# A change to a kernel

A Trainium2 kernel in Tile for eight cores. Each change is traced through the code before it is run; then its result is given, and at the end why.

## The inputs

From the reference program:

~~~python
kernel_name = 'mk_seq_postln_d1_jaxref_r4_e854fa'
~~~

The reference program's inputs, by name, type and shape, before any split over the cores:

~~~text
L0_attn_hidden_states: bfloat16 [2, 2048, 256]
L0_attn_Wq: bfloat16 [256, 256]
L0_attn_bq: bfloat16 [256]
L0_attn_Wk: bfloat16 [256, 256]
L0_attn_bk: bfloat16 [256]
L0_attn_Wv: bfloat16 [256, 256]
L0_attn_bv: bfloat16 [256]
L0_ffn_W_r: bfloat16 [256, 256]
L0_ffn_W_k: bfloat16 [256, 256]
L0_ffn_W_v: bfloat16 [256, 256]
L0_ffn_mu_r: bfloat16 [256]
L0_ffn_mu_k: bfloat16 [256]
~~~

## The kernel

This version passes the check below. Lines that stand in the diff are not repeated here, as marked.

~~~python
import contextlib
import numpy as np
import ml_dtypes
import concourse.bass as bass
import concourse.tile as tile
from concourse import mybir
BF = mybir.dt.bfloat16
F32 = mybir.dt.float32
ACT = mybir.ActivationFunctionType
ALU = mybir.AluOpType
GROUPS = [list(range(8))]
S = 2048
D = 256
NA = 386
def input_shard_spec():
    return {"L0_attn_hidden_states": ("core_a", None, None)}
def _rope():
    inv = np.power(np.float32(10000.0), np.float32(-2.0) * np.arange(8, dtype=np.float32) / np.float32(16.0))
    ang = np.arange(S, dtype=np.float32)[:, None] * inv[None, :].astype(np.float32)
    cos, sin = np.repeat(np.cos(ang), 2, axis=1).T, np.repeat(np.sin(ang), 2, axis=1).T
    sgn = np.where(np.arange(16) % 2 == 0, -1.0, 1.0)[:, None]
    slot = np.concatenate([cos, sin * sgn], axis=0)
    return np.tile(slot, (4, 1)).astype(np.float32)
def _tables():
    tab = _rope()
    tabe = np.zeros((4, 128, 2), np.float32)
    mask = np.ones((4, 2, 1), np.float32)
    for c in range(4):
        tabe[c] = tab[:, np.array([512 * c + 127, (512 * c - 1) % S])]
    mask[0, 1, 0] = 0.0
    m = np.arange(128)
    ident = np.eye(128, dtype=np.float32)
    dup = ((m[:, None] // 32 == m[None, :] // 32) & (m[:, None] % 16 == m[None, :] % 16)).astype(np.float32)
    return tab, tabe, mask, np.concatenate([ident, dup], axis=1)
def kernel(tc, ins, outs):
    nc = tc.nc
    x = ins["L0_attn_hidden_states"]
    out = outs[0]
    bf = ml_dtypes.bfloat16
    tab_np, tabe_np, mask_np, const_np = _tables()
    tab_d = nc.inline_tensor(tab_np.astype(bf), name="ropetab")
    tabe_d = nc.inline_tensor(tabe_np.astype(bf), name="ropeext")
    mask_d = nc.inline_tensor(mask_np, name="maskx")
    const_d = nc.inline_tensor(const_np.astype(bf), name="constm")
# ... lines 45 to 51 stand in the diff
        ps_mi = st.enter_context(tc.psum_pool(name="ps_mi", bufs=1))
        pid = nc.sync.partition_id()
        xs = [cp.tile([128, 4, D], BF, name=f"xs{s}") for s in range(4)]
        tab = [cp.tile([128, 512], BF, name=f"tab{s}") for s in range(4)]
        wq = cp.tile([128, 2, D], BF, name="wq")
        wkk = cp.tile([128, 2, D], BF, name="wkk")
        wv = cp.tile([128, 2, D], BF, name="wv")
        const = cp.tile([128, 256], BF, name="const")
        brow = cp.tile([1, 2, 256], BF, name="brow")
        tabe = cp.tile([128, 2], BF, name="tabe")
        maskx = cp.tile([2, 1], F32, name="maskx")
        xe = cp.tile([2, D], BF, name="xe")
# ... lines 64 to 92 stand in the diff
        one = cp.tile([1, 1], BF, name="one")
        eps = cp.tile([128, 1], F32, name="eps")
        vaug = cp.tile([128, 16, 16, 32], BF, name="vaug")
        wst = {n: cp.tile([128, 2, 4, 128], BF, name="wst" + n) for n in "kq"}
        bst = cp.tile([1, 2, 4, 128], BF, name="bst")
        bcol = cp.tile([128, 8], F32, name="bcol")
        xT = [cp.tile([128, 2, 512], BF, name=f"xT{s}") for s in range(4)]
        xeT = cp.tile([128, 2, 2], BF, name="xeT")
        KT = [[cp.tile([128, 512], BF, name=f"KT{g}{s}") for s in range(4)] for g in range(4)]
        QTA = [cp.tile([128, NA], BF, name=f"QTA{g}") for g in range(4)]
        QTB = cp.tile([128, 4, 128], BF, name="QTB")
        xbv = cp.tile([128, 4, D], F32, name="xbv")
        xbve = cp.tile([2, D], F32, name="xbve")
        mv1 = cp.tile([128, 4, 2], F32, name="mv1")
        rs1 = cp.tile([128, 4], F32, name="rs1")
# ... lines 108 to 128 stand in the diff
        for n in ("W_r", "W_k", "W_v"):
            nc.gpsimd.dma_start(out=wf[n][:], in_=ins["L0_ffn_" + n].rearrange("(h p) d -> p h d", p=128))
# ... lines 131 to 249 stand in the diff
            rd = wk.tile([128, 16], F32, tag="rd", name="rd")
            nc.vector.reciprocal(out=rd[:r, :], in_=v[:, :, 16])
            t = wk.tile([128, 16, 16], F32, tag=f"hh{idx}", name=f"hh{idx}", bufs=1)
            hh[idx] = t
# ... lines 254 to 268 stand in the diff
                scalar2=rs1[:r, idx : idx + 1],
# ... lines 270 to 338 stand in the diff
        eB = cp.tile([128, 8, D], BF, name="eB")
        def gather(src, dst):
            with tc.collective(replica_groups=GROUPS, shared_outs=[dst], sems=1) as cc:
                (recv,) = cc.sems
# ... lines 343 to 368 stand in the diff
                        sc[:, b, u * n : u * n + n],
                        lhsT=KT[g][s][p, t * 128 : t * 128 + 128],
                        rhs=QTA[g][p, :] if blk == "A" else QTB[p, g, :],
                        start=True,
# ... lines 373 to 401 stand in the diff
                    stop=k == 15,
# ... lines 403 to 462 stand in the diff
                    nc.tensor.matmul(
# ... lines 464 to 530 stand in the diff
~~~

## The check

Each version is built for the chip and then run in the instruction-level simulator with its race detector on. The run must end, and the outputs must be finite and agree with the reference within bounds. A version can fail by a data race, a semaphore race, a deadlock, NaN or inf, wrong values, a read of memory that it has not written, or a refusal by the build. The simulator fills memory that was never written with NaN and refuses most reads of bytes that still belong to an earlier tile. Tile gives a tile its slot at its first write; tiles of one tag take their slots in the order in which the code first writes them, while other ready work may be reordered; a deadlock over slots is found when the kernel is built.

## Change 1, to the kernel above

~~~diff
--- before.py
+++ after.py
@@ -45,7 +45,7 @@
     PE, AC, DV = mybir.EngineType.PE, mybir.EngineType.Activation, mybir.EngineType.DVE
     with contextlib.ExitStack() as st:
         cp = st.enter_context(tc.sbuf_pool(name="cp", bufs=1))
-        pp = st.enter_context(tc.sbuf_pool(name="pp", bufs=5))
+        pp = st.enter_context(tc.sbuf_pool(name="pp", bufs=8))
         wk = st.enter_context(tc.sbuf_pool(name="wk", bufs=2))
         ps_sc = st.enter_context(tc.psum_pool(name="ps_sc", bufs=2))
         ps_av = st.enter_context(tc.psum_pool(name="ps_av", bufs=1))
@@ -64,29 +64,32 @@
         bvb = cp.tile([128, D], BF, name="bvb")
         mu = cp.tile([128, 2, 2], BF, name="mu")
         wf = {n: cp.tile([128, 2, D], BF, name=n) for n in ("W_r", "W_k", "W_v")}
-        offs = [nc.sync.snap(((pid + s) % 4) * 512) for s in range(4)]
+        off0 = nc.sync.snap((pid % 4) * 512)
+        nc.scalar.dma_start(out=const[:], in_=const_d[:, :])
+        nc.scalar.dma_start(out=wq[:], in_=ins["L0_attn_Wq"].rearrange("(h p) d -> p h d", p=128))
+        nc.scalar.dma_start(out=wkk[:], in_=ins["L0_attn_Wk"].rearrange("(h p) d -> p h d", p=128))
+        nc.gpsimd.dma_start(out=brow[:, 0, :], in_=ins["L0_attn_bq"][None, :])
+        nc.gpsimd.dma_start(out=brow[:, 1, :], in_=ins["L0_attn_bk"][None, :])
+        nc.scalar.preload_act_table_set("natural_log_exp_and_others")
+        nc.sync.dma_start(out=xs[0][:, 0, :], in_=x[0][bass.ds(off0, 128), :])
+        nc.sync.dma_start(out=tab[0][:], in_=tab_d[:, bass.ds(off0, 512)])
+        nc.sync.dma_start(
+            out=xs[0][:, 1:4, :], in_=x[0][bass.ds(off0 + 128, 384), :].rearrange("(t p) d -> p t d", p=128)
+        )
+        offs = [off0] + [nc.sync.snap(((pid + s) % 4) * 512) for s in range(1, 4)]
+        c4 = nc.sync.snap(pid % 4)
         def load_slab(s):
             nc.sync.dma_start(
                 out=xs[s][:], in_=x[0][bass.ds(offs[s], 512), :].rearrange("(t p) d -> p t d", p=128)
             )
-        def load_tab(s):
             nc.sync.dma_start(out=tab[s][:], in_=tab_d[:, bass.ds(offs[s], 512)])
-        nc.scalar.dma_start(out=const[:], in_=const_d[:, :])
-        nc.scalar.dma_start(out=wq[:], in_=ins["L0_attn_Wq"].rearrange("(h p) d -> p h d", p=128))
-        nc.scalar.dma_start(out=wkk[:], in_=ins["L0_attn_Wk"].rearrange("(h p) d -> p h d", p=128))
-        nc.scalar.dma_start(out=brow[:, 0, :], in_=ins["L0_attn_bq"][None, :])
-        nc.scalar.dma_start(out=brow[:, 1, :], in_=ins["L0_attn_bk"][None, :])
-        nc.scalar.preload_act_table_set("natural_log_exp_and_others")
-        load_slab(0)
-        c4 = nc.sync.snap(pid % 4)
         nc.sync.dma_start(out=xe[0:1, :], in_=x[0][bass.ds(offs[0] + 127, 1), :])
         nc.sync.dma_start(out=xe[1:2, :], in_=x[0][bass.ds(offs[3] + 511, 1), :])
-        load_tab(0)
         nc.sync.dma_start(out=tabe[:], in_=tabe_d[bass.ds(c4, 1), :, :].rearrange("o p f -> (o p) f"))
-        nc.scalar.dma_start(out=wv[:], in_=ins["L0_attn_Wv"].rearrange("(h p) d -> p h d", p=128))
-        for s in range(1, 4):
-            load_slab(s)
-            load_tab(s)
+        load_slab(1)
+        nc.sync.dma_start(out=wv[:], in_=ins["L0_attn_Wv"].rearrange("(h p) d -> p h d", p=128))
+        load_slab(2)
+        load_slab(3)
         nc.sync.dma_start(out=maskx[:], in_=mask_d[bass.ds(c4, 1), :, :].rearrange("o p f -> (o p) f"))
         ident = const[:, 0:128]
         dup = const[:, 128:256]
@@ -108,21 +111,32 @@
         mv2 = cp.tile([128, 3, 2], F32, name="mv2")
         rs2 = cp.tile([128, 3], F32, name="rs2")
         def stack(src, dst, eng):
-            eng.tensor_copy(out=dst[:, :, 0:16], in_=src)
-            s2 = src.rearrange("p a (i two) -> p a i two", two=2)
-            d2 = dst[:, :, 16:32].rearrange("p a (i two) -> p a i two", two=2)
-            eng.tensor_copy(out=d2[:, :, :, 0], in_=s2[:, :, :, 1])
-            eng.tensor_copy(out=d2[:, :, :, 1], in_=s2[:, :, :, 0])
-        def stack_w(n, w, eng):
-            stack(
-                w[:].rearrange("p h (a e) -> p (h a) e", e=16),
-                wst[n][:].rearrange("p h g (a e) -> p (h g a) e", e=32),
-                eng,
-            )
-        stack_w("k", wkk, nc.gpsimd)
+            eng.tensor_copy(out=dst[..., 0:16], in_=src)
+            nd = len(src.shape)
+            pat = "p a (i two) -> p a i two" if nd == 3 else "p b a (i two) -> p b a i two"
+            s2 = src.rearrange(pat, two=2)
+            d2 = dst[..., 16:32].rearrange(pat, two=2)
+            eng.tensor_copy(out=d2[..., 0], in_=s2[..., 1])
+            eng.tensor_copy(out=d2[..., 1], in_=s2[..., 0])
+        def stack_w(n, w, eng, g0, g1):
+            for h in range(2) if g1 - g0 > 1 else (slice(0, 2),):
+                s = w[:, h, 64 * g0 : 64 * g1]
+                d = wst[n][:, h, g0:g1, :]
+                if isinstance(h, slice):
+                    stack(
+                        s.rearrange("p h (a e) -> p h a e", e=16),
+                        d.rearrange("p h g (a e) -> p h (g a) e", e=32),
+                        eng,
+                    )
+                else:
+                    stack(
+                        s.rearrange("p (a e) -> p a e", e=16), d.rearrange("p g (a e) -> p (g a) e", e=32), eng
+                    )
         nc.gpsimd.memset(vaug[:, 0:4, :, 16:32], 1.0)
         nc.gpsimd.memset(vaug[:, 4:16, :, 16:32], 1.0)
         nc.gpsimd.memset(mv1[:], 1.0)
+        stack_w("q", wq, nc.gpsimd, 1, 4)
+        stack_w("k", wkk, nc.gpsimd, 1, 4)
         nc.gpsimd.dma_start(out=bvb[:], in_=ins["L0_attn_bv"][None, :].to_broadcast([128, D]))
         for i, n in enumerate(("mu_r", "mu_k")):
             nc.gpsimd.dma_start(out=mu[:, i, :], in_=ins["L0_ffn_" + n].rearrange("(h p) -> p h", p=128))
@@ -131,119 +145,137 @@
         for t in (1, 2, 3, 0):
             nc.gpsimd.tensor_add(out=xbv[:, t, :], in0=xs[0][:, t, :], in1=bvb[:])
         nc.gpsimd.tensor_add(out=xbve[:], in0=xe[:], in1=bvb[0:2, :])
-        def transpose_slab(s):
-            ps = ps_mi.tile([128, 2, 512], BF, tag="mi", name="tps")
+        mib = ps_mi.tile([128, 2, 256], F32, tag="mi", name="mib")
+        turn = [0]
+        def mi(shape, dt, name):
+            v = mib[:, turn[0], :]
+            turn[0] ^= 1
+            if dt == BF:
+                v = v.bitcast(BF)
+            n = int(np.prod(shape[1:]))
+            v = v[:, 0:n]
+            return v if len(shape) == 2 else v.rearrange("p (a b) -> p a b", a=shape[1])
+        def transpose_slab(s, h):
+            ps = mi([128, 512], BF, "tps")
             for t in range(4):
-                for h in range(2):
-                    nc.tensor.transpose(
-                        ps[:, h, 128 * t : 128 * t + 128], xs[s][:, t, h * 128 : (h + 1) * 128], ident
-                    )
-            nc.vector.tensor_copy(out=xT[s][:], in_=ps[:])
-        def proj_k(g, s, pool=None, tag="mi"):
-            ps = (pool or ps_mi).tile([128, 512], F32, tag=tag, name="kps")
-            for h in range(2):
-                nc.tensor.matmul(ps[:], lhsT=wst["k"][:, h, g, :], rhs=xT[s][:, h, :], start=h == 0, stop=h == 1)
+                nc.tensor.transpose(
+                    ps[:, 128 * t : 128 * t + 128], xs[s][:, t, h * 128 : (h + 1) * 128], ident
+                )
+            nc.vector.tensor_copy(out=xT[s][:, h, :], in_=ps)
+        def proj_k(g, s, lo, hi):
+            ps = mi([128, hi - lo], F32, "kps")
+            for h in range(2):
+                nc.tensor.matmul(
+                    ps, lhsT=wst["k"][:, h, g, :], rhs=xT[s][:, h, lo:hi], start=h == 0, stop=h == 1
+                )
             nc.vector.scalar_tensor_tensor(
-                out=KT[g][s][:], in0=ps[:], scalar=bcol[:, 4 + g : 5 + g], in1=tab[s][:], op0=ALU.add, op1=ALU.mult
+                out=KT[g][s][:, lo:hi],
+                in0=ps,
+                scalar=bcol[:, 4 + g : 5 + g],
+                in1=tab[s][:, lo:hi],
+                op0=ALU.add,
+                op1=ALU.mult,
             )
         qtmp = {}
-        def proj_qa1(g, pool=None, tag="mi"):
-            ps = (pool or ps_mi).tile([128, NA], F32, tag=tag, name="qps")
-            for rhs, lo, n in ((xT[0], 0, 384), (xeT, 384, 2)):
+        def q_first(g, parts, key):
+            n = sum(p[1] for p in parts)
+            ps = mi([128, n], F32, "qps")
+            t = wk.tile([128, n], BF, tag=f"qt{key}", name="qtmp")
+            qtmp[g, key] = t
+            lo = 0
+            for rhs, m, tb in parts:
                 for h in range(2):
-                    r = rhs[:, h, 128:512] if n == 384 else rhs[:, h, :]
                     nc.tensor.matmul(
-                        ps[:, lo : lo + n], lhsT=wst["q"][:, h, g, :], rhs=r, start=h == 0, stop=h == 1
+                        ps[:, lo : lo + m], lhsT=wst["q"][:, h, g, :], rhs=rhs(h), start=h == 0, stop=h == 1
                     )
-            t = wk.tile([128, NA], BF, tag="qtmp", name="qtmp")
-            qtmp[g] = t
-            for lo, n, tb in ((0, 384, tab[0][:, 128:512]), (384, 2, tabe[:])):
+                lo += m
+            lo = 0
+            for rhs, m, tb in parts:
                 nc.vector.scalar_tensor_tensor(
-                    out=t[:, lo : lo + n],
-                    in0=ps[:, lo : lo + n],
+                    out=t[:, lo : lo + m],
+                    in0=ps[:, lo : lo + m],
                     scalar=bcol[:, g : g + 1],
                     in1=tb,
                     op0=ALU.add,
                     op1=ALU.mult,
                 )
-        def proj_qa2(g, pool=None, tag="mi", eng=None):
-            ps = (pool or ps_mi).tile([128, NA], F32, tag=tag, name="qps2")
-            nc.tensor.matmul(ps[:], lhsT=dup, rhs=qtmp[g][:], start=True, stop=True)
+                lo += m
+        def q_second(g, key, dst, eng=None):
+            t = qtmp[g, key]
+            ps = mi([128, t.shape[1]], F32, "qps2")
+            nc.tensor.matmul(ps, lhsT=dup, rhs=t[:], start=True, stop=True)
             if eng is nc.scalar:
-                nc.scalar.copy(out=QTA[g][:], in_=ps[:])
+                nc.scalar.copy(out=dst, in_=ps)
             else:
-                nc.vector.tensor_copy(out=QTA[g][:], in_=ps[:])
-        def proj_qb1():
-            ps = ps_mi.tile([128, 4, 128], F32, tag="mi", name="qbps")
-            for g in range(4):
-                for h in range(2):
-                    nc.tensor.matmul(
-                        ps[:, g, :], lhsT=wst["q"][:, h, g, :], rhs=xT[0][:, h, 0:128], start=h == 0, stop=h == 1
-                    )
-            t = wk.tile([128, 4, 128], BF, tag="qbtmp", name="qbtmp", bufs=1)
-            qtmp["B"] = t
-            for g in range(4):
-                nc.vector.scalar_tensor_tensor(
-                    out=t[:, g, :],
-                    in0=ps[:, g, :],
-                    scalar=bcol[:, g : g + 1],
-                    in1=tab[0][:, 0:128],
-                    op0=ALU.add,
-                    op1=ALU.mult,
-                )
-        def proj_qb2():
-            ps = ps_mi.tile([128, 512], F32, tag="mi", name="qbps2")
-            nc.tensor.matmul(ps[:], lhsT=dup, rhs=qtmp["B"][:].rearrange("p g n -> p (g n)"), start=True, stop=True)
-            nc.vector.tensor_copy(out=QTB[:].rearrange("p g n -> p (g n)"), in_=ps[:])
-        def proj_v(t2):
-            ps = ps_mi.tile([128, 2, 256], F32, tag="mi", name="vps")
-            for i in range(2):
-                s, t = divmod(2 * t2 + i, 4)
-                for h in range(2):
-                    nc.tensor.matmul(
-                        ps[:, i, :],
-                        lhsT=xT[s][:, h, t * 128 : t * 128 + 128],
-                        rhs=wv[:, h, :],
-                        start=h == 0,
-                        stop=h == 1,
-                    )
-            nc.vector.tensor_copy(
-                out=vaug[:, 2 * t2 : 2 * t2 + 2, :, 0:16], in_=ps[:].rearrange("p i (a e) -> p i a e", e=16)
-            )
+                nc.vector.tensor_copy(out=dst, in_=ps)
+        def qa1(g, i):
+            if i == 0:
+                q_first(g, [(lambda h: xT[0][:, h, 128:320], 192, tab[0][:, 128:320])], 0)
+            else:
+                q_first(
+                    g,
+                    [(lambda h: xT[0][:, h, 320:512], 192, tab[0][:, 320:512]), (lambda h: xeT[:, h, :], 2, tabe[:])],
+                    1,
+                )
+        def qa2(g, i, eng=None):
+            q_second(g, i, QTA[g][:, 0:192] if i == 0 else QTA[g][:, 192:NA], eng)
+        def qb1(g):
+            q_first(g, [(lambda h: xT[0][:, h, 0:128], 128, tab[0][:, 0:128])], "B")
+        def qb2(g, eng=None):
+            q_second(g, "B", QTB[:, g, :], eng)
+        vdone = set()
+        def proj_v(k):
+            s, t = divmod(k, 4)
+            ps = mi([128, 256], F32, "vps")
+            for h in range(2):
+                nc.tensor.matmul(
+                    ps, lhsT=xT[s][:, h, t * 128 : t * 128 + 128], rhs=wv[:, h, :], start=h == 0, stop=h == 1
+                )
+            nc.vector.tensor_copy(out=vaug[:, k, :, 0:16], in_=ps.rearrange("p (a e) -> p a e", e=16))
+            vdone.add(k)
         wT = {}
-        def ffn_weights(n, i):
-            ps = ps_mi.tile([128, 2, 256], BF, tag="mi", name="wps")
-            for ch in range(2):
-                for dh in range(2):
-                    nc.tensor.transpose(
-                        ps[:, ch, dh * 128 : dh * 128 + 128], wf[n][:, dh, ch * 128 : ch * 128 + 128], ident
-                    )
-            t = cp.tile([128, 2, 256], BF, name=n + "T")
-            nc.vector.tensor_copy(out=t[:], in_=ps[:])
+        wtmp = {}
+        def ffn_weights(n, i, ch):
+            ps = mi([128, 256], BF, "wps")
+            for dh in range(2):
+                nc.tensor.transpose(
+                    ps[:, dh * 128 : dh * 128 + 128], wf[n][:, dh, ch * 128 : ch * 128 + 128], ident
+                )
+            if ch == 0:
+                wtmp[n] = cp.tile([128, 2, 256], BF, name=n + "T")
+            t = wtmp[n]
+            nc.vector.tensor_copy(out=t[:, ch, :], in_=ps)
             if i is None:
                 wT[n] = t
                 return
-            cur = cp.tile([128, 2, 256], BF, name=n + "cur")
-            prv = cp.tile([128, 2, 256], BF, name=n + "prv")
-            muf = cp.tile([128, 2], F32, name=n + "mu")
-            muc = cp.tile([128, 2], F32, name=n + "muc")
-            nc.gpsimd.tensor_copy(out=muf[:], in_=mu[:, i, :])
-            nc.gpsimd.tensor_scalar(out=muc[:], in0=mu[:, i, :], scalar1=-1.0, scalar2=1.0, op0=ALU.mult, op1=ALU.add)
-            for ch in range(2):
-                for o, m in ((cur, muf), (prv, muc)):
-                    nc.gpsimd.tensor_scalar(
-                        out=o[:, ch, :], in0=t[:, ch, :], scalar1=m[:, ch : ch + 1], scalar2=None, op0=ALU.mult
-                    )
-            wT[n] = (cur, prv)
+            if ch == 0:
+                muf = cp.tile([128, 2], F32, name=n + "mu")
+                muc = cp.tile([128, 2], F32, name=n + "muc")
+                nc.gpsimd.tensor_copy(out=muf[:], in_=mu[:, i, :])
+                nc.gpsimd.tensor_scalar(
+                    out=muc[:], in0=mu[:, i, :], scalar1=-1.0, scalar2=1.0, op0=ALU.mult, op1=ALU.add
+                )
+                wT[n] = (
+                    cp.tile([128, 2, 256], BF, name=n + "cur"),
+                    cp.tile([128, 2, 256], BF, name=n + "prv"),
+                    muf,
+                    muc,
+                )
+            cur, prv, muf, muc = wT[n]
+            for o, m in ((cur, muf), (prv, muc)):
+                nc.gpsimd.tensor_scalar(
+                    out=o[:, ch, :], in0=t[:, ch, :], scalar1=m[:, ch : ch + 1], scalar2=None, op0=ALU.mult
+                )
         ctxT = {}
         hh = {}
         x1s = {}
         x1T = {"A": cp.tile([128, 2, 385], BF, name="x1TA"), "B": cp.tile([128, 2, 129], BF, name="x1TB")}
-        def rstd(dst, var):
+        def ln_var(dst, var):
             nc.scalar.activation(out=dst, in_=var, func=ACT.Ln, bias=eps[: dst.shape[0], :])
+        def ln_rs(dst):
             nc.scalar.activation(out=dst, in_=dst, func=ACT.Exp, scale=-0.5)
-        def pa(lo, r, idx, resid):
-            ps = ps_mi.tile([128, 4, 128], BF, tag="mi", name="cps")
+        def pa_t(lo, r, idx):
+            ps = mi([128, 4, 128], BF, "cps")
             for g in range(4):
                 nc.tensor.transpose(ps[:r, g, :], ctxT["A", g][:, lo : lo + r], ident)
             v = ps[:r].rearrange("p g (a e) -> p (g a) e", e=32)
@@ -254,15 +286,18 @@
             nc.vector.tensor_tensor(
                 out=t[:r], in0=v[:, :, 0:16], in1=rd[:r, :].unsqueeze(2).to_broadcast([r, 16, 16]), op=ALU.mult
             )
-            h2 = t[:r].rearrange("p a e -> p (a e)")
-            nc.vector.tensor_tensor(out=h2, in0=h2, in1=resid, op=ALU.add)
+        def pa_add(idx, r, resid, eng):
+            h2 = hh[idx][:r].rearrange("p a e -> p (a e)")
+            eng.tensor_tensor(out=h2, in0=h2, in1=resid, op=ALU.add)
+        def pa_bn(idx, r):
+            h2 = hh[idx][:r].rearrange("p a e -> p (a e)")
             bn = wk.tile([128, 6], F32, tag="bn", name="bn")
             nc.vector.bn_stats(out=bn[:r, :], in_=h2)
             nc.vector.bn_aggr(out=mv1[:r, idx, :], in_=bn[:r, :])
-        def norm1(idx, r):
+        def norm1(idx, r, eng):
             x1 = wk.tile([128, D], BF, tag=f"x1{idx}", name=f"x1{idx}", bufs=1)
             x1s[idx] = x1
-            nc.vector.tensor_scalar(
+            eng.tensor_scalar(
                 out=x1[:r, :],
                 in0=hh[idx][:r].rearrange("p a e -> p (a e)"),
                 scalar1=mv1[:r, idx, 0:1],
@@ -270,69 +305,74 @@
                 op0=ALU.subtract,
                 op1=ALU.mult,
             )
-            return x1
+        def norm_ext():
+            norm1(3, 2, nc.vector)
+            x1 = x1s[3]
+            nc.vector.tensor_scalar(out=x1[0:2, :], in0=x1[0:2, :], scalar1=maskx[:], scalar2=None, op0=ALU.mult)
         def px_ext():
-            x1 = norm1(3, 2)
-            nc.vector.tensor_scalar(out=x1[0:2, :], in0=x1[0:2, :], scalar1=maskx[:], scalar2=None, op0=ALU.mult)
-            ps = ps_mi.tile([128, 2, 2], BF, tag="mi", name="xps")
+            x1 = x1s[3]
+            ps = mi([128, 2, 2], BF, "xps")
             for h in range(2):
                 nc.tensor.transpose(ps[:, h, :], x1[0:2, h * 128 : h * 128 + 128], ident[0:2, 0:2])
             nc.vector.tensor_copy(out=x1T["A"][:, :, 0:1], in_=ps[:, :, 0:1])
             nc.vector.tensor_copy(out=x1T["B"][:, :, 0:1], in_=ps[:, :, 1:2])
-        def px(j):
-            x1 = norm1(j, 128)
-            ps = ps_mi.tile([128, 2, 128], BF, tag="mi", name="xps")
+        def px(blk, j, x1):
+            ps = mi([128, 2, 128], BF, "xps")
             for h in range(2):
                 nc.tensor.transpose(ps[:, h, :], x1[:, h * 128 : h * 128 + 128], ident)
-            nc.vector.tensor_copy(out=x1T["A"][:, :, 1 + 128 * j : 129 + 128 * j], in_=ps[:])
+            nc.vector.tensor_copy(out=x1T[blk][:, :, 1 + 128 * j : 129 + 128 * j], in_=ps)
         def mixed(blk, j, n):
             xt = x1T[blk]
             return [(wT[n][0], h, xt[:, h, 1 + 128 * j : 129 + 128 * j]) for h in range(2)] + [
                 (wT[n][1], h, xt[:, h, 128 * j : 128 * j + 128]) for h in range(2)
             ]
-        rps, es, kas, ys = {}, {}, {}, {}
-        def r_mm(blk, j, pool=None, tag="mi"):
-            ps = (pool or ps_mi).tile([128, 256], F32, tag=tag, name="rps")
+        rps, es, kps, krs, kas, ys = {}, {}, {}, {}, {}, {}
+        def r_mm(blk, j):
+            ps = mi([128, 256], F32, "rps")
             for i, (w, h, a) in enumerate(mixed(blk, j, "W_r")):
-                nc.tensor.matmul(ps[:], lhsT=a, rhs=w[:, h, :], start=i == 0, stop=i == 3)
+                nc.tensor.matmul(ps, lhsT=a, rhs=w[:, h, :], start=i == 0, stop=i == 3)
             rps[blk, j] = ps
         def r_exp(blk, j):
-            e = wk.tile([128, D], F32, tag="e", name="e")
-            nc.scalar.activation(out=e[:], in_=rps[blk, j][:], func=ACT.Exp, scale=-1.0)
+            e = wk.tile([128, D], F32, tag=f"e{j}", name="e", bufs=1)
+            nc.scalar.activation(out=e[:], in_=rps[blk, j], func=ACT.Exp, scale=-1.0)
             es[blk, j] = e
-        def r_rec(blk, j):
+        def r_add(blk, j, eng):
             e = es[blk, j]
-            nc.vector.tensor_scalar(out=e[:], in0=e[:], scalar1=1e30, scalar2=1.0, op0=ALU.min, op1=ALU.add)
-            nc.vector.reciprocal(out=e[:], in_=e[:])
-        def k_mm(blk, j, pool=None, tag="mi", eng=None):
-            ps = (pool or ps_mi).tile([128, 2, 128], F32, tag=tag, name="kps2")
+            eng.tensor_scalar(out=e[:], in0=e[:], scalar1=1e30, scalar2=1.0, op0=ALU.min, op1=ALU.add)
+        def r_rec(blk, j, i):
+            e = es[blk, j][:, 128 * i : 128 * i + 128]
+            nc.vector.reciprocal(out=e, in_=e)
+        def k_mm(blk, j):
+            ps = mi([128, 2, 128], F32, "kps2")
             for dh in range(2):
                 for i, (w, h, a) in enumerate(mixed(blk, j, "W_k")):
                     nc.tensor.matmul(
                         ps[:, dh, :], lhsT=w[:, h, dh * 128 : dh * 128 + 128], rhs=a, start=i == 0, stop=i == 3
                     )
-            kr = wk.tile([128, 2, 128], BF, tag="kr", name="kr")
-            ka = wk.tile([128, 2, 128], BF, tag="ka", name="ka")
-            if eng is nc.scalar:
-                nc.scalar.activation(out=kr[:], in_=ps[:], func=ACT.Relu)
-                nc.scalar.activation(out=ka[:], in_=kr[:], func=ACT.Square)
-            else:
-                nc.vector.tensor_scalar(out=kr[:], in0=ps[:], scalar1=0.0, scalar2=None, op0=ALU.max)
-                nc.vector.tensor_tensor(out=ka[:], in0=kr[:], in1=kr[:], op=ALU.mult)
+            kr = wk.tile([128, 2, 128], BF, tag=f"kr{j}", name="kr", bufs=1)
+            nc.vector.tensor_scalar(out=kr[:], in0=ps, scalar1=0.0, scalar2=None, op0=ALU.max)
+            krs[blk, j] = kr
+        def k_sq(blk, j, eng):
+            ka = wk.tile([128, 2, 128], BF, tag=f"ka{j}", name="ka", bufs=1)
+            kr = krs[blk, j]
+            eng.tensor_tensor(out=ka[:], in0=kr[:], in1=kr[:], op=ALU.mult)
             kas[blk, j] = ka
-        def v_mm(blk, j, x1, mv):
-            ps = ps_mi.tile([128, 256], F32, tag="mi", name="vps2")
-            for h in range(2):
-                nc.tensor.matmul(ps[:], lhsT=kas[blk, j][:, h, :], rhs=wT["W_v"][:, h, :], start=h == 0, stop=h == 1)
+        def v_mm(blk, j):
+            ps = mi([128, 256], F32, "vps2")
+            for h in range(2):
+                nc.tensor.matmul(ps, lhsT=kas[blk, j][:, h, :], rhs=wT["W_v"][:, h, :], start=h == 0, stop=h == 1)
             y = wk.tile([128, D], F32, tag=f"y{blk}{j}", name=f"y{blk}{j}", bufs=1)
             ys[blk, j] = y
-            nc.vector.tensor_tensor(out=y[:], in0=ps[:], in1=es[blk, j][:], op=ALU.mult)
-            nc.vector.tensor_tensor(out=y[:], in0=y[:], in1=x1[:], op=ALU.add)
+            nc.vector.tensor_tensor(out=y[:], in0=ps, in1=es[blk, j][:], op=ALU.mult)
+        def y_add(blk, j, x1, eng):
+            y = ys[blk, j]
+            eng.tensor_tensor(out=y[:], in0=y[:], in1=x1[:], op=ALU.add)
+        def y_bn(blk, j, mv):
             bn = wk.tile([128, 6], F32, tag="bn", name="bn")
-            nc.vector.bn_stats(out=bn[:], in_=y[:])
+            nc.vector.bn_stats(out=bn[:], in_=ys[blk, j][:])
             nc.vector.bn_aggr(out=mv, in_=bn[:])
-        def final_norm(dst, y, mv, rs):
-            nc.vector.tensor_scalar(out=dst, in0=y[:], scalar1=mv, scalar2=rs, op0=ALU.subtract, op1=ALU.mult)
+        def final_norm(dst, y, mv, rs, eng):
+            eng.tensor_scalar(out=dst, in0=y[:], scalar1=mv, scalar2=rs, op0=ALU.subtract, op1=ALU.mult)
         yA = cp.tile([128, 3, D], BF, name="yA")
         yB = cp.tile([128, D], BF, name="yB")
         eA = cp.tile([128, 8, 3, D], BF, name="eA")
@@ -343,26 +383,29 @@
                 inc = cc.remote_dma_broadcast_einops(dst, src, remote_sem=recv, repeat="R p f -> S p R f")
                 cc.wait_inc(recv, inc, acquire=[dst])
         ov = out.rearrange("b (c t p) d -> p (b c) t d", c=4, t=4, p=128)
-        groups = []
-        for blk, n in (("A", NA), ("B", 128)):
-            per = 512 // n
-            banks = [
-                [(blk, g, k, h) for k in range(k0, k0 + per)]
-                for g in range(4)
-                for k0 in range(0, 16, per)
-                for h in range(4)
-            ]
-            for i in range(0, len(banks), 3):
-                groups.append((blk, n, banks[i : i + 3]))
-        n_a = sum(1 for g in groups if g[0] == "A")
-        scs, pts, av = {}, {}, {}
+        W = {"A": NA, "B": 128}
+        first = [("B", 0, 1 + i // 4, i % 4) for i in range(12)]
+        groups = [[[("B", 0, 0, h) for h in range(4)]], [first[b::3] for b in range(3)]]
+        banks = [[("A", g, k, h)] for g in range(4) for k in range(16) for h in range(4)]
+        a_end = 2 + (len(banks) - 1) // 3
+        banks += [
+            [("B", g, k, h) for k in range(k0, k0 + 4)]
+            for g in range(4)
+            for k0 in range(4 if g == 0 else 0, 16, 4)
+            for h in range(4)
+        ]
+        groups += [banks[i : i + 3] for i in range(0, len(banks), 3)]
+        scs, pts, avs = {}, {}, {}
+        avB = []
         def scores(i):
-            blk, n, banks = groups[i]
             sc = ps_sc.tile([128, 3, 512], F32, tag="sc", name="sc")
             scs[i] = sc
-            for u in range(len(banks[0])):
-                for b, units in enumerate(banks):
-                    _, g, k, h = units[u]
+            for u in range(4):
+                for b, units in enumerate(groups[i]):
+                    if u >= len(units):
+                        continue
+                    blk, g, k, h = units[u]
+                    n = W[blk]
                     p = slice(32 * h, 32 * h + 32)
                     s, t = divmod(k, 4)
                     nc.tensor.matmul(
@@ -373,29 +416,44 @@
                         stop=True,
                     )
         def expo(i):
-            blk, n, banks = groups[i]
-            w = len(banks[0]) * n
-            pt = pp.tile([128, 3, w], BF, tag="pt", name="pt")
+            if i < 2:
+                pt = cp.tile([128, 3, 512], BF, name=f"ptx{i}")
+            else:
+                pt = pp.tile([128, 3, 512], BF, tag="pt", name="pt")
             pts[i] = pt
-            nb = len(banks)
-            nc.scalar.activation(out=pt[:, 0:nb, :], in_=scs[i][:, 0:nb, 0:w], func=ACT.Exp, scale=0.25)
+            b = 0
+            while b < len(groups[i]):
+                w = len(groups[i][b]) * W[groups[i][b][0][0]]
+                e = b
+                while e < len(groups[i]) and len(groups[i][e]) * W[groups[i][e][0][0]] == w:
+                    e += 1
+                nc.scalar.activation(out=pt[:, b:e, 0:w], in_=scs[i][:, b:e, 0:w], func=ACT.Exp, scale=0.25)
+                b = e
         pend = []
-        def av_burst(i, flush=False):
-            if i is not None:
-                blk, n, banks = groups[i]
-                for u in range(len(banks[0])):
-                    for b, units in enumerate(banks):
-                        pend.append((units[u], i, b, u, n))
+        def av_add(i):
+            for u in range(4):
+                for b, units in enumerate(groups[i]):
+                    if u < len(units):
+                        pend.append((units[u], i, b, u))
+            pend.sort(key=lambda q: q[0][:2])
+        def av_burst(cap=99):
             if not pend:
                 return
-            pend.sort(key=lambda q: q[0][:2])
             cur = pend[0][0][:2]
-            while pend and pend[0][0][:2] == cur:
-                (blk, g, k, h), gi, b, u, n = pend.pop(0)
-                if (blk, g) not in av:
-                    av[blk, g] = ps_av.tile([128, n], F32, tag="av", name="av")
+            if cur[0] == "B" and ("A", 3) not in ctxT:
+                return
+            while pend and cap and pend[0][0][:2] == cur and pend[0][0][2] in vdone:
+                (blk, g, k, h), gi, b, u = pend.pop(0)
+                cap -= 1
+                n = W[blk]
+                if blk == "A" and (blk, g) not in avs:
+                    avs[blk, g] = ps_av.tile([128, n], F32, tag="av", name="av")
+                if blk == "B":
+                    if not avB:
+                        avB.append(ps_av.tile([128, 4, 128], F32, tag="av", name="avB"))
+                    avs[blk, g] = avB[0][:, g, :]
                 nc.tensor.matmul(
-                    av[blk, g][32 * h : 32 * h + 32, :],
+                    avs[blk, g][32 * h : 32 * h + 32, :],
                     lhsT=vaug[:, k, 4 * g + h, :],
                     rhs=pts[gi][:, b, u * n : u * n + n],
                     start=k == 0,
@@ -403,60 +461,112 @@
                 )
                 if k == 15 and h == 3:
                     t = cp.tile([128, n], BF, name=f"ctxT{blk}{g}")
-                    nc.vector.tensor_copy(out=t[:], in_=av[blk, g][:])
+                    nc.vector.tensor_copy(out=t[:], in_=avs[blk, g][:])
                     ctxT[blk, g] = t
+        hb = cp.tile([128, 16, 16], F32, name="hb")
+        bnb = cp.tile([128, 2, 6], F32, name="bnb")
+        def pb(g0, g1, i):
+            m = g1 - g0
+            ps = mi([128, m, 128], BF, "cpsB")
+            for g in range(g0, g1):
+                nc.tensor.transpose(ps[:, g - g0, :], ctxT["B", g][:], ident)
+            v = ps.rearrange("p g (a e) -> p (g a) e", e=32)
+            rd = wk.tile([128, 4 * m], F32, tag=f"rdB{i}", name="rd", bufs=1)
+            nc.vector.reciprocal(out=rd[:], in_=v[:, :, 16])
+            o = hb[:, 4 * g0 : 4 * g1, :]
+            nc.vector.tensor_tensor(
+                out=o, in0=v[:, :, 0:16], in1=rd[:].unsqueeze(2).to_broadcast([128, 4 * m, 16]), op=ALU.mult
+            )
+            o2 = o.rearrange("p a e -> p (a e)")
+            nc.vector.tensor_tensor(out=o2, in0=o2, in1=xbv[:, 0, 64 * g0 : 64 * g1], op=ALU.add)
+            nc.vector.bn_stats(out=bnb[:, i, :], in_=o2)
         feed, pre = {}, {}
-        def at(slot, fn, before=False):
-            (pre if before else feed).setdefault(slot, []).append(fn)
-        early = [lambda: proj_v(0), lambda: proj_v(1)]
-        for s in range(1, 4):
-            early += [
-                lambda s=s: transpose_slab(s),
-                lambda s=s: proj_k(0, s),
-                lambda s=s: proj_v(2 * s),
-                lambda s=s: proj_v(2 * s + 1),
-            ]
+        def at(slot, *fns):
+            feed.setdefault(slot, []).extend(fns)
+        def act(slot, *fns):
+            pre.setdefault(slot, []).extend(fns)
+        def V(k):
+            return lambda: proj_v(k)
+        def T(s, h):
+            return lambda: transpose_slab(s, h)
+        def K(g, s, i):
+            return lambda: proj_k(g, s, 256 * i, 256 * i + 256)
+        early = [
+            (V(0), V(1)),
+            (T(1, 0), T(1, 1)),
+            (V(2), V(3)),
+            (K(0, 1, 0), K(0, 1, 1)),
+            (V(4), V(5)),
+            (T(2, 0), T(2, 1)),
+            (V(6), V(7)),
+            (K(0, 2, 0), K(0, 2, 1)),
+            (T(3, 0), T(3, 1)),
+            (V(8), V(9)),
+            (K(0, 3, 0), K(0, 3, 1)),
+            (V(10), V(11)),
+            (V(12), V(13)),
+            (V(14), V(15)),
+        ]
         for i, f in enumerate(early):
-            at(i, f)
+            at(2 + i, *f)
         later = []
         for g in range(1, 4):
-            later += [lambda g=g: proj_qa1(g), lambda g=g: proj_qa2(g)]
-            later += [lambda g=g, s=s: proj_k(g, s) for s in range(4)]
-        later += [proj_qb1, proj_qb2]
-        later += [lambda: ffn_weights("W_r", 0), lambda: ffn_weights("W_k", 1), lambda: ffn_weights("W_v", None)]
+            later += [lambda g=g, i=i: qa1(g, i) for i in range(2)]
+            later += [lambda g=g, i=i: qa2(g, i) for i in range(2)]
+            later += [K(g, s, i) for s in range(4) for i in range(2)]
+        for g in range(1, 4):
+            later += [lambda g=g: qb1(g), lambda g=g: qb2(g)]
+        for n, i in (("W_r", 0), ("W_k", 1), ("W_v", None)):
+            later += [lambda n=n, i=i, ch=ch: ffn_weights(n, i, ch) for ch in range(2)]
         for i, f in enumerate(later):
-            at(15 + 2 * i, f)
-        B0 = n_a
-        at(B0 + 2, lambda: pa(384, 2, 3, xbve[:]))
+            at(2 + len(early) + i, f)
+        Z = a_end + 1
+        VE, PO = nc.vector, nc.gpsimd
+        at(Z + 1, lambda: pa_t(384, 2, 3), lambda: pa_add(3, 2, xbve[:], VE), lambda: pa_bn(3, 2))
         for j in range(3):
-            at(B0 + 3 + j, lambda j=j: pa(128 * j, 128, j, xbv[:, j + 1, :]))
-        at(B0 + 7, lambda: rstd(rs1[:], mv1[:, :, 1]), before=True)
-        at(B0 + 7, px_ext)
-        for j in range(3):
-            at(B0 + 7 + j, lambda j=j: px(j))
-            s = B0 + 10 + 3 * j
-            at(s, lambda j=j: r_mm("A", j))
-            at(s + 1, lambda j=j: r_exp("A", j), before=True)
-            at(s + 1, lambda j=j: k_mm("A", j))
-            at(s + 1, lambda j=j: r_rec("A", j))
-            at(s + 2, lambda j=j: v_mm("A", j, x1s[j], mv2[:, j, :]))
+            at(Z + 1 + j, lambda j=j: pa_t(128 * j, 128, j), lambda j=j: pa_add(j, 128, xbv[:, j + 1, :], PO))
+            at(Z + 2 + j, lambda j=j: pa_bn(j, 128))
+        act(Z + 6, lambda: ln_var(rs1[:], mv1[:, :, 1]))
+        act(Z + 7, lambda: ln_rs(rs1[:]))
+        at(Z + 7, norm_ext, lambda: norm1(0, 128, VE), lambda: norm1(1, 128, VE), lambda: norm1(2, 128, PO))
+        at(Z + 8, px_ext, lambda: px("A", 0, x1s[0]))
+        at(Z + 9, lambda: px("A", 1, x1s[1]), lambda: px("A", 2, x1s[2]))
+        at(Z + 10, lambda: r_mm("A", 0), lambda: r_mm("A", 1))
+        act(Z + 11, lambda: r_exp("A", 0), lambda: r_exp("A", 1))
+        at(Z + 11, lambda: k_mm("A", 0), lambda: k_mm("A", 1))
+        at(Z + 11, lambda: k_sq("A", 0, PO), lambda: k_sq("A", 1, PO))
+        at(Z + 11, lambda: r_add("A", 0, VE), lambda: r_rec("A", 0, 0), lambda: r_rec("A", 0, 1))
+        at(Z + 12, lambda: r_mm("A", 2), lambda: k_mm("A", 2), lambda: k_sq("A", 2, PO))
+        act(Z + 13, lambda: r_exp("A", 2))
+        at(Z + 13, lambda: v_mm("A", 0), lambda: y_add("A", 0, x1s[0], PO))
+        at(Z + 13, lambda: r_add("A", 1, VE), lambda: r_rec("A", 1, 0), lambda: r_rec("A", 1, 1))
+        at(Z + 14, lambda: v_mm("A", 1), lambda: y_add("A", 1, x1s[1], PO), lambda: y_bn("A", 0, mv2[:, 0, :]))
+        at(Z + 14, lambda: r_add("A", 2, VE), lambda: r_rec("A", 2, 0), lambda: r_rec("A", 2, 1))
+        at(Z + 15, lambda: v_mm("A", 2), lambda: y_add("A", 2, x1s[2], PO), lambda: y_bn("A", 1, mv2[:, 1, :]))
+        at(Z + 16, lambda: y_bn("A", 2, mv2[:, 2, :]))
+        act(Z + 17, lambda: ln_var(rs2[:], mv2[:, :, 1]))
+        act(Z + 18, lambda: ln_rs(rs2[:]))
         def finish_a():
-            rstd(rs2[:], mv2[:, :, 1])
             for j in range(3):
-                final_norm(yA[:, j, :], ys["A", j], mv2[:, j, 0:1], rs2[:, j : j + 1])
+                final_norm(yA[:, j, :], ys["A", j], mv2[:, j, 0:1], rs2[:, j : j + 1], VE if j < 2 else PO)
             gather(yA[:].rearrange("p t d -> p (t d)"), eA[:].rearrange("p r t d -> p r (t d)"))
             for t in range(3):
                 nc.sync.dma_start(out=ov[:, :, t + 1, :], in_=eA[:, :, t, :])
-        at(B0 + 20, finish_a, before=True)
+        at(Z + 18, finish_a, lambda: pb(0, 3, 0))
         with tc.manual_schedule(engines={PE, AC, DV}):
             nc.vector.memset(one[:], 1.0)
-            nc.vector.memset(eps[:], 1e-5)
-            stack_w("q", wq, nc.vector)
+            nc.vector.memset(eps, 1e-5)
+            stack_w("q", wq, nc.vector, 0, 1)
             stack(
                 brow[:].rearrange("p h (a e) -> p (h a) e", e=16),
                 bst[:].rearrange("p h g (a e) -> p (h g a) e", e=32),
                 nc.vector,
             )
+            stack_w("k", wkk, nc.vector, 0, 1)
+            ps = mi([128, 2, 128], BF, "tp0")
+            for h in range(2):
+                nc.tensor.transpose(ps[:, h, :], xs[0][:, 0, h * 128 : (h + 1) * 128], ident)
+            nc.vector.tensor_copy(out=xT[0][:, :, 0:128], in_=ps)
             bps = ps_av.tile([128, 8], F32, tag="av", name="bps")
             for i in range(2):
                 for g in range(4):
@@ -464,67 +574,67 @@
                         bps[:, 4 * i + g : 4 * i + g + 1], lhsT=bst[:, i, g, :], rhs=one[:], start=True, stop=True
                     )
             nc.vector.tensor_copy(out=bcol[:], in_=bps[:])
+            qb1(0)
+            proj_k(0, 0, 0, 128)
             tp = ps_sc.tile([128, 3, 1024], BF, tag="sc", name="tp0")
-            tv = tp[:, 0:1, :].rearrange("p o (h n) -> p (o h) n", h=2)
-            for t in range(4):
-                for h in range(2):
+            for h in range(2):
+                for t in range(1, 4):
                     nc.tensor.transpose(
-                        tv[:, h, 128 * t : 128 * t + 128], xs[0][:, t, h * 128 : (h + 1) * 128], ident
+                        tp[:, h, 128 * t : 128 * t + 128], xs[0][:, t, h * 128 : (h + 1) * 128], ident
                     )
-            nc.vector.tensor_copy(out=xT[0][:, 0, :], in_=tv[:, 0, :])
-            nc.scalar.copy(out=xT[0][:, 1, :], in_=tv[:, 1, :])
-            for h in range(2):
-                nc.tensor.transpose(tp[:, 1, 2 * h : 2 * h + 2], xe[:, h * 128 : (h + 1) * 128], ident[0:2, 0:2])
-            nc.vector.tensor_copy(out=xeT[:].rearrange("p h n -> p (h n)"), in_=tp[:, 1, 0:4])
-            proj_qa1(0, ps_sc, "sc")
-            proj_k(0, 0)
-            proj_qa2(0, ps_sc, "sc", nc.scalar)
+            qb2(0, nc.scalar)
             scores(0)
-            for i in range(len(groups)):
+            nc.vector.tensor_copy(out=xT[0][:, 0, 128:512], in_=tp[:, 0, 128:512])
+            nc.scalar.copy(out=xT[0][:, 1, 128:512], in_=tp[:, 1, 128:512])
+            for h in range(2):
+                nc.tensor.transpose(tp[:, 2, 2 * h : 2 * h + 2], xe[:, h * 128 : (h + 1) * 128], ident[0:2, 0:2])
+            proj_k(0, 0, 128, 320)
+            proj_k(0, 0, 320, 512)
+            nc.vector.tensor_copy(out=xeT[:].rearrange("p h n -> p (h n)"), in_=tp[:, 2, 0:4])
+            qa1(0, 0)
+            qa1(0, 1)
+            expo(0)
+            scores(1)
+            qa2(0, 0)
+            qa2(0, 1)
+            av_add(0)
+            for i in range(1, len(groups)):
                 for f in pre.get(i, ()):
                     f()
                 expo(i)
                 if i + 1 < len(groups):
                     scores(i + 1)
-                if i >= 1:
-                    av_burst(i - 1)
+                av_burst(6 if i < 16 else 99)
+                av_add(i)
                 for f in feed.get(i, ()):
                     f()
-            av_burst(len(groups) - 1)
             while pend:
-                av_burst(None)
-            ps = ps_mi.tile([128, 4, 128], BF, tag="mi", name="cpsB")
-            for g in range(4):
-                nc.tensor.transpose(ps[:, g, :], ctxT["B", g][:], ident)
-            v = ps[:].rearrange("p g (a e) -> p (g a) e", e=32)
-            rd = wk.tile([128, 16], F32, tag="rd", name="rd")
-            nc.vector.reciprocal(out=rd[:], in_=v[:, :, 16])
-            hb = cp.tile([128, 16, 16], F32, name="hb")
-            nc.vector.tensor_tensor(
-                out=hb[:], in0=v[:, :, 0:16], in1=rd[:].unsqueeze(2).to_broadcast([128, 16, 16]), op=ALU.mult
-            )
-            h2 = hb[:].rearrange("p a e -> p (a e)")
-            nc.vector.tensor_tensor(out=h2, in0=h2, in1=xbv[:, 0, :], op=ALU.add)
-            bn = wk.tile([128, 6], F32, tag="bn", name="bn")
+                av_burst()
+            pb(3, 4, 1)
             mvb = cp.tile([128, 2], F32, name="mvb")
             rsb = cp.tile([128, 1], F32, name="rsb")
-            nc.vector.bn_stats(out=bn[:], in_=h2)
-            nc.vector.bn_aggr(out=mvb[:], in_=bn[:])
-            rstd(rsb[:], mvb[:, 1:2])
+            nc.vector.bn_aggr(out=mvb[:], in_=bnb[:].rearrange("p a b -> p (a b)"))
+            ln_var(rsb[:], mvb[:, 1:2])
+            ln_rs(rsb[:])
             x1b = cp.tile([128, D], BF, name="x1b")
-            final_norm(x1b[:], h2, mvb[:, 0:1], rsb[:])
-            ps = ps_mi.tile([128, 2, 128], BF, tag="mi", name="xpsB")
-            for h in range(2):
-                nc.tensor.transpose(ps[:, h, :], x1b[:, h * 128 : h * 128 + 128], ident)
-            nc.vector.tensor_copy(out=x1T["B"][:, :, 1:129], in_=ps[:])
-            r_mm("B", 0, ps_sc, "sc")
+            h2 = hb[:].rearrange("p a e -> p (a e)")
+            final_norm(x1b[:], h2, mvb[:, 0:1], rsb[:], VE)
+            px("B", 0, x1b)
+            r_mm("B", 0)
             r_exp("B", 0)
-            k_mm("B", 0, ps_sc, "sc", nc.scalar)
-            r_rec("B", 0)
+            e = es["B", 0]
+            VE.tensor_scalar(out=e[:], in0=e[:], scalar1=1e18, scalar2=None, op0=ALU.min)
+            nc.scalar.activation(out=e[:], in_=e[:], func=ACT.Ln, bias=1.0)
+            nc.scalar.activation(out=e[:], in_=e[:], func=ACT.Exp, scale=-1.0)
+            k_mm("B", 0)
+            k_sq("B", 0, VE)
             mvc = cp.tile([128, 2], F32, name="mvc")
             rsc = cp.tile([128, 1], F32, name="rsc")
-            v_mm("B", 0, x1b, mvc[:])
-            rstd(rsc[:], mvc[:, 1:2])
-            final_norm(yB[:], ys["B", 0], mvc[:, 0:1], rsc[:])
+            v_mm("B", 0)
+            y_add("B", 0, x1b, VE)
+            y_bn("B", 0, mvc[:])
+            ln_var(rsc[:], mvc[:, 1:2])
+            ln_rs(rsc[:])
+            final_norm(yB[:], ys["B", 0], mvc[:, 0:1], rsc[:], VE)
         gather(yB[:], eB[:])
         nc.sync.dma_start(out=ov[:, :, 0, :], in_=eB[:])
~~~

### Trace

1. Hunks in order.
 - `pp` goes from 5 to 8 buffers. Loads are reordered, `xs[0]` is split into two DMAs, and `brow` moves to the GpSimd queue.
 - `stack`/`stack_w` are split by head group.
 - `mib`, one [128,2,256] F32 PSUM tile, is used by halves through `mi()` in place of many "mi" tiles. All projections are cut to fit 256 F32 columns.
 - FFN helpers are split, and some of their work goes to GpSimd.
 - `groups` is rebuilt: two B starter groups, then A, then the remaining B. `avB` is one tile for four g. `av_burst` gets a cap and a `vdone` gate.
 - `pb` splits block B's normalisation. The slot timetable is new, and so is the prologue, with `memset(eps, 1e-5)`. The tail uses Ln/Exp for the sigmoid.

2. Loads. `xs[0][:, 0, :]` takes rows off0..off0+127, and `xs[0][:, 1:4, :]` takes off0+128 with 384 rows, so all four t are covered. `tab[0]`, `xe`, `tabe`, `wv` and slabs 1 to 3 are each still written once. `c4` is snapped before `tabe` and `maskx`. Closed.

3. `stack_w`. For groups 1 to 3, `w[:, h, 64:256]` gives 12 heads and `wst[n][:, h, 1:4, :]` gives 12 slots of 32. For group 0, the slice branch gives [128,2,4,16] into [128,2,4,32], and the five-name pattern drops `two` by index, leaving partition plus three dims. The GpSimd and DVE calls together fill all of `wst`. Closed.

4. PSUM space. `ps_sc` takes 2 × 3 banks, `ps_av` one and `mib` 2 × 256 × 4 = 2048 bytes, one bank: eight in all. `tp0`, 3 × 1024 bf16, is three banks. This fits.

5. Do the two halves of `mib` break accumulation? The Trainium skill's PSUM page says a first matmul clears the written-bits of the whole bank on its quadrants. Each group in `proj_k`, `q_first`, `r_mm`, `k_mm` and `v_mm` runs from start to stop before the next group opens, and PE matmuls run in program order. No group is open when another starts. DVE or ACT reading one half while PE writes the other touches one tile and one bank, and Tile serialises that pair. Closed.

6. Is a half overwritten before its late reader? `r_mm("A",0)` and `r_mm("A",1)` at Z+10 take both halves. `act(Z + 11, ...)` reads both before the `k_mm` calls at Z+11. At Z+12, `r_mm` 2 and `k_mm` 2 take one half each, and `r_exp` 2 is first in slot Z+13. The `later` list has 48 entries in slots 16 to 63, clear of Z = 88. Closed.

7. Timetable. A has 256 banks and the later B has 60, so 316 banks make 106 groups and `len(groups)` is 108. `a_end` = 2 + 255//3 = 87, Z = 88, and the last feed slot is 106. Bank m lies in group 2 + m//3.
 - KT[0][1] is first needed by bank 16, group 7, scored in slot 6. K(0,1) is fed in slot 5.
 - KT[0][2]: bank 32, group 12, scored in slot 11, fed in slot 9. KT[0][3]: group 18, scored in slot 17, fed in slot 12.
 - g = 1: bank 64, group 23, scored in slot 22. QTA[1] is complete in slot 19 and K(1,0,0) is fed in slot 20.
 - g = 2 starts in group 44 and g = 3 in group 66, after feeds ending at 39 and 51.
 Producers precede readers. Closed.

8. The AV queue. A0 units enter from slot 2, three per slot, against a cap of six. Bank 40 (k = 10) is in group 15 and is taken in slot 16, after V(10) in slot 13. Slot 88 finishes A3, and slot 89 takes the B0 backlog. B2's last bank 299 is in group 101, so `ctxT["B",2]` appears in slot 102, before `pb(0, 3, 0)` in slot 106. The final `while pend` loop ends, because `("A",3)` is in `ctxT`. A `pt` tile is held about two slots of eight. The starter groups use their own `ptx` tiles. No deadlock is found.

9. `avB` holds four g as columns of one bank. Does g = 1 opening clear g = 0? The sort by `[:2]` and the break on `cur` finish all of (B,0), including its copy, before (B,1). Within one g the four h are different column quadrants, whose bits are independent. Closed.

10. GpSimd operands. `pa_add`, `norm1(2,...)`, `k_sq`, `y_add` and `final_norm` for j = 2 all use SBUF tiles; the PSUM steps stay on DVE. The `kr0`, `ka0` and `e0` tags reused by B are last read by A0 long before. Closed.

11. `nc.vector.memset(eps, 1e-5)` passes the tile without a slice. The Trainium skill does not say whether a builder call takes that. It stays a small open point for a refusal.

12. `pb` gives `bn_stats` 192 and 64 elements. Whether `bn_aggr` weighs unequal counts is not shown by the printed lines. The Trainium skill does not say.

13. Score matmuls and row tiles. `p = slice(32 * h, 32 * h + 32)` makes both operands start at partition 32h, so each matmul has K = 32 in row tile h. Its output `sc[:, b, u * n : u * n + n]` covers all 128 partitions of bank b.
 In the removed code a bank was `[(blk, g, k, h) for k in range(k0, k0 + per)]`: one h per bank, hence one row tile per bank, with the inner `b` loop walking over banks. The new A banks have a single unit, and the later B banks still have one h each. Those keep the pattern.

14. Group 0 is `[[("B", 0, 0, h) for h in range(4)]]`: one bank, four units, h = 0, 1, 2, 3. In `scores(0)` the issue is:
 - u=0: rows 0-31, bank 0, columns 0-127
 - u=1: rows 32-63, bank 0, columns 128-255
 - u=2: rows 64-95, bank 0, columns 256-383
 - u=3: rows 96-127, bank 0, columns 384-511
 Does anything hold the second behind the first? No read or copy stands between them. All are PE instructions into one tile, so they have only queue order. The Trainium skill's TensorE page says matmuls in different row groups run concurrently, starting about 4 ns apart. Its PSUM page says different row tiles may not access one bank at the same time, that software must keep them apart, and that disjoint columns still collide in a bank × quadrant. All four outputs share all four quadrants, so the suspicion is not closed.

15. Group 1, `first[b::3]`: bank 0 gets i = 0, 3, 6, 9, that is h = 0, 3, 2, 1. The issue order puts i = 0 (h 0, bank 0), then 1 and 2 in other banks, then i = 3 (h 3, bank 0). Row tiles 0 and 3 can again be in flight on one bank. This is the same fault, slightly more spaced.

16. Could Tile separate them? Its bank tracking serialises two different engines. Two TensorE instructions get queue order only, and the row-tile case is its stated exception. Here four row tiles share `sc`.

17. Ranking. The row-tile collision in `scores(0)` is met first at run time and does not depend on the data, and `scores(1)` repeats it. The unsliced `eps` would be met earlier, at the build, but rests on unknown builder behaviour. Unequal `bn_stats` counts come last and are weak. The forecast is a PSUM bank conflict between concurrent score matmuls.

Verdict before the run: it fails with a data race (chance of passing: 25 in 100).

### Result

The version failed with a data race.

~~~text
concourse.bass_interp.WorkerRaceCondition: Worker process crashed during simulation: 1 (exit code 1), 2 (exit code 1), 3 (exit code 1), 4 (exit code 1), 5 (exit code 1), 6 (exit code 1), 7 (exit code 1), 8 (exit code 1)
Worker 1 raised bass_rust.PsumBankConflict: PSUM bank conflict (core 0): PE WRITE(sc_271) and the earlier PE WRITE(sc_271) both use PSUM bank 3, partitions 0-31, and nothing orders them: the earlier instruction is PE instruction #44 and engine PE is only synchronized with PE instructions through #42. PSUM collision: two Tensor Engine matmuls from different row tiles (stationary operands at SBUF partitions 0 and 32, tiling mode 32x128) write the same PSUM bank quadrant (partitions 0-127 and 0-127) without ordering. The PE array runs different row tiles of one tiling mode concurrently; on trn2 t [cut]
Prior Instruction I-272 :  PE Matmult wait:S[Activation_88]>=1 out=[dt.float32@sc_271_set:[[1536, 128], [1, 128]]] in=[dt.bfloat16@QTB_187_set:[[512, 32], [1, 128]], dt.bfloat16@KT00_167_set:[[512, 32], [1, 128]]] start_tensor_calc=True stop_tensor_calc=True tile_size=(32, 128) tile_position=(0, 0) ldweights=False  layer=timed_kernel
Current Instruction I-273 :  PE Matmult out=[dt.float32@sc_271_set+128:[[1536, 128], [1, 128]]] in=[dt.bfloat16@QTB_187_set+16384:[[512, 32], [1, 128]], dt.bfloat16@KT00_167_set+16384:[[512, 32], [1, 128]]] start_tensor_calc=True stop_tensor_calc=True tile_size=(32, 128) tile_position=(32, 0) ldweights=False  layer=timed_kernel
Prior Instruction Traceback:
File "kernel.py", line 586, in kernel
scores(0)
File "kernel.py", line 411, in scores
nc.tensor.matmul(
~~~

## Trying a fix

Step 14 found it: I-272 is u=0 of `scores(0)` (position (0, 0)) and I-273 is u=1 (position (32, 0), output +128), in PSUM bank 3; earlier #44 lies beyond synchronized #42. Step 15 is mended too. Each bank needs one h; the displaced h=3 units get their own bank.

~~~diff
--- before.py
+++ after.py
@@ -385,8 +385,11 @@
         ov = out.rearrange("b (c t p) d -> p (b c) t d", c=4, t=4, p=128)
         W = {"A": NA, "B": 128}
-        first = [("B", 0, 1 + i // 4, i % 4) for i in range(12)]
-        groups = [[[("B", 0, 0, h) for h in range(4)]], [first[b::3] for b in range(3)]]
+        groups = [
+            [[("B", 0, 0, h)] for h in range(3)],
+            [[("B", 0, k, h) for k in range(1, 4)] for h in range(3)],
+        ]
         banks = [[("A", g, k, h)] for g in range(4) for k in range(16) for h in range(4)]
         a_end = 2 + (len(banks) - 1) // 3
+        banks.append([("B", 0, k, 3) for k in range(4)])
         banks += [
             [("B", g, k, h) for k in range(k0, k0 + 4)]
~~~

Every score bank now holds one h, so one row tile. With 317 banks there are still 108 groups and `a_end` stays 87. B2's last bank is 300, in group 102, so its context is copied in slot 103, before `pb(0, 3, 0)` in slot 106. The h=3 units keep k order. Remaining risks are a hidden race in the shared `mib` bank, where `px_ext` mixes tile sizes, and wrong values elsewhere. Chance of passing: 77 in 100.

The patched version passed the check.

The pass confirms that one h per bank clears both starter groups; the patched version was not run on a chip. The patch cures the fault: within one `sc` tile no bank is written by two row tiles, and no wait was added. A later `sc` tile may use the same bank for another h, because its matmuls must wait for the exponential's read of the earlier tile. It gives up a part of the early start, since the four h = 3 starter units now run after block A's score banks. The two starter groups were regrouped together, so neither regrouping is proven alone. No further place to mend shows.

## Why change 1 failed

The rule that decides the case comes from the Trainium skill's PSUM page: different row tiles of one tiling mode may not write one bank × quadrant unordered. Disjoint columns do not help, and queue order does not separate them. The earlier kernel had the same matmul, but its banks were built as `[(blk, g, k, h) for k in range(k0, k0 + per)]`, one h each.

A run on the chip would go wrong too: the page measured such writes as error 1004 at four or more fp32 columns per matmul, and these have 128.

The trace in hindsight. The forecast was right, and step 14 decided it. Step 15's second site, `first[b::3]`, was never reached by a failing run, and the patched version replaced that grouping too. The doubt of step 11 is settled: the build accepted `nc.vector.memset(eps, 1e-5)`, since the failure came in simulation. The doubt of step 12, unequal `bn_stats` counts, is settled for this check by the patched version, which leaves `pb` alone and passed.

To carry over. When a change regroups matmuls that use only a part of the array's rows, such as the K = 32 ones here, into shared PSUM banks, list the stationary operand's start partition of every unit in each bank. Different row tiles that write one bank × quadrant can collide even at disjoint columns, unless something beyond TensorE queue order, such as a wait for a read between them, orders the two writes.
